# A change to a kernel

A Trainium2 kernel in raw Bass. Each change is traced through the code before it is run; then its result is given, and at the end why.

## The reference

~~~python
import numpy as np
import jax
import jax.numpy as jnp
def _softmax(x, axis=-1):
    return jax.nn.softmax(x, axis=axis)
def _gelu(x):
    return jax.nn.gelu(x, approximate=True)
def _silu(x):
    return jax.nn.silu(x)
def _sigmoid(x):
    return jax.nn.sigmoid(x)
def _layernorm(x, axis=-1, eps=1e-05):
    m = jnp.mean(x, axis=axis, keepdims=True)
    v = jnp.var(x, axis=axis, keepdims=True)
    return (x - m) / jnp.sqrt(v + eps)
def _scatter_add(tgt, idx, src, axis=0):
    return tgt.at[idx].add(src)
def _segment_sum(src, seg, n):
    return jax.ops.segment_sum(src, seg, n)
kernel_name = 'mk_prb_d1_jaxref_r8_953e90'
def setup_inputs(seed: int=0):
    np.random.seed(seed)
    _w = jnp.asarray
    def _L0_attn_setup():
        import math
        import jax, jax.numpy as jnp
        import numpy as np
        B, S, D, H = (4, 128, 128, 16)
        HD = D // H
        EPS = 1e-05
        def _sinusoidal_encodings(length, d):
            pos = jnp.arange(length, dtype=jnp.float32)
            inv_freq = 1.0 / 10000.0 ** (jnp.arange(0.0, d, 2.0) / d)
            angles = pos[:, None] * inv_freq[None, :]
            enc = jnp.zeros((length, d), dtype=jnp.float32)
            enc = enc.at[:, 0::2].set(jnp.sin(angles))
            enc = enc.at[:, 1::2].set(jnp.cos(angles))
            return enc
        def _relative_shift(emb):
            b, h, l1, l2 = emb.shape
            padded = jnp.concatenate([jnp.zeros((b, h, l1, 1), emb.dtype), emb], axis=-1)
            padded = padded.reshape(b, h, l2 + 1, l1)
            return padded[:, :, 1:, :].reshape(b, h, l1, l2)
        key = jax.random.key(seed)
        ks = jax.random.split(key, 12)
        s = 0.02
        inp = {'x': jax.random.normal(ks[0], (B, S, D), dtype=jnp.float32), 'Wq': jax.random.normal(ks[1], (D, D), dtype=jnp.float32) * s, 'bq': jnp.zeros((D,), jnp.float32), 'Wk': jax.random.normal(ks[2], (D, D), dtype=jnp.float32) * s, 'bk': jnp.zeros((D,), jnp.float32), 'Wv': jax.random.normal(ks[3], (D, D), dtype=jnp.float32) * s, 'bv': jnp.zeros((D,), jnp.float32), 'Wpos': jax.random.normal(ks[4], (D, D), dtype=jnp.float32) * s, 'Wf': jax.random.normal(ks[5], (D, D), dtype=jnp.float32) * s, 'bf': jnp.zeros((D,), jnp.float32), 'u': jax.random.normal(ks[6], (H, HD), dtype=jnp.float32) * s, 'v': jax.random.normal(ks[7], (H, HD), dtype=jnp.float32) * s, 'gamma': jnp.ones((D,), jnp.float32), 'beta': jnp.zeros((D,), jnp.float32)}
        return inp
    _L0_attn_in = _L0_attn_setup()
    def _L0_ffn_setup():
        import jax, jax.numpy as jnp
        import numpy as np
        B, T, D, F, E, TOPK = (4, 256, 128, 344, 8, 2)
        key = jax.random.key(seed)
        k1, k2, k3, k4 = jax.random.split(key, 4)
        x = jax.random.normal(k1, (B, T, D), dtype=jnp.float32)
        W13 = jax.random.normal(k2, (E, D, 2 * F), dtype=jnp.float32) * 0.02
        W2 = jax.random.normal(k3, (E, F, D), dtype=jnp.float32) * 0.02
        Wr = jax.random.normal(k4, (D, E), dtype=jnp.float32) * 0.02
        return {'x': x, 'W13': W13, 'W2': W2, 'Wr': Wr}
    _L0_ffn_in = _L0_ffn_setup()
    _d = {'L0_attn_x': _L0_attn_in['x'], 'L0_attn_Wq': _L0_attn_in['Wq'], 'L0_attn_bq': _L0_attn_in['bq'], 'L0_attn_Wk': _L0_attn_in['Wk'], 'L0_attn_bk': _L0_attn_in['bk'], 'L0_attn_Wv': _L0_attn_in['Wv'], 'L0_attn_bv': _L0_attn_in['bv'], 'L0_attn_Wpos': _L0_attn_in['Wpos'], 'L0_attn_Wf': _L0_attn_in['Wf'], 'L0_attn_bf': _L0_attn_in['bf'], 'L0_attn_u': _L0_attn_in['u'], 'L0_attn_v': _L0_attn_in['v'], 'L0_attn_gamma': _L0_attn_in['gamma'], 'L0_attn_beta': _L0_attn_in['beta'], 'L0_ffn_W13': _L0_ffn_in['W13'], 'L0_ffn_W2': _L0_ffn_in['W2'], 'L0_ffn_Wr': _L0_ffn_in['Wr']}
    _x0 = _d['L0_attn_x']
    _d['L0_attn_x'] = jax.random.normal(jax.random.fold_in(jax.random.key(seed), 1), (8, 512, 128), dtype=_x0.dtype)
    del _x0
    return _d
def reference(L0_attn_x, L0_attn_Wq, L0_attn_bq, L0_attn_Wk, L0_attn_bk, L0_attn_Wv, L0_attn_bv, L0_attn_Wpos, L0_attn_Wf, L0_attn_bf, L0_attn_u, L0_attn_v, L0_attn_gamma, L0_attn_beta, L0_ffn_W13, L0_ffn_W2, L0_ffn_Wr):
    def _L0_attn_ref(x, Wq, bq, Wk, bk, Wv, bv, Wpos, Wf, bf, u, v, gamma, beta):
        import math
        import jax, jax.numpy as jnp
        import numpy as np
        B, S, D, H = (4, 128, 128, 16)
        HD = D // H
        EPS = 1e-05
        def _sinusoidal_encodings(length, d):
            pos = jnp.arange(length, dtype=jnp.float32)
            inv_freq = 1.0 / 10000.0 ** (jnp.arange(0.0, d, 2.0) / d)
            angles = pos[:, None] * inv_freq[None, :]
            enc = jnp.zeros((length, d), dtype=jnp.float32)
            enc = enc.at[:, 0::2].set(jnp.sin(angles))
            enc = enc.at[:, 1::2].set(jnp.cos(angles))
            return enc
        def _relative_shift(emb):
            b, h, l1, l2 = emb.shape
            padded = jnp.concatenate([jnp.zeros((b, h, l1, 1), emb.dtype), emb], axis=-1)
            padded = padded.reshape(b, h, l2 + 1, l1)
            return padded[:, :, 1:, :].reshape(b, h, l1, l2)
        b, s, d = x.shape
        mu = jnp.mean(x, axis=-1, keepdims=True)
        var = jnp.mean((x - mu) ** 2, axis=-1, keepdims=True)
        xn = (x - mu) * jax.lax.rsqrt(var + EPS) * gamma + beta
        pe = _sinusoidal_encodings(s, d)
        q = (xn @ Wq + bq).reshape(b, s, H, HD)
        k = (xn @ Wk + bk).reshape(b, s, H, HD)
        val = (xn @ Wv + bv).reshape(b, s, H, HD)
        p = (pe @ Wpos).reshape(s, H, HD)
        AC = jnp.einsum('bihd,bjhd->bhij', q + u, k)
        BD = jnp.einsum('bihd,jhd->bhij', q + v, p)
        BD = _relative_shift(BD)
        attn = jax.nn.softmax((AC + BD) / math.sqrt(d), axis=-1)
        out = jnp.einsum('bhij,bjhd->bihd', attn, val).reshape(b, s, d)
        out = out @ Wf + bf
        return out
    def _L0_ffn_ref(x, W13, W2, Wr):
        import jax, jax.numpy as jnp
        import numpy as np
        B, T, D, F, E, TOPK = (4, 256, 128, 344, 8, 2)
        b, t, d = x.shape
        xf = x.reshape(-1, d)
        n = xf.shape[0]
        logits = xf @ Wr
        probs = jax.nn.softmax(logits, axis=-1)
        top_probs, top_idx = jax.lax.top_k(probs, TOPK)
        top_probs = top_probs / top_probs.sum(axis=-1, keepdims=True)
        cw = jnp.zeros((n, E), dtype=xf.dtype).at[jnp.arange(n)[:, None], top_idx].add(top_probs)
        out = jnp.zeros_like(xf)
        for e in range(E):
            x13 = xf @ W13[e]
            x1, x3 = jnp.split(x13, 2, axis=-1)
            h = jax.nn.silu(x1) * x3
            out = out + cw[:, e:e + 1] * (h @ W2[e])
        return out.reshape(b, t, d)
    x = L0_attn_x
    xn = _layernorm(x, axis=-1)
    x = x + _L0_attn_ref(xn, L0_attn_Wq, L0_attn_bq, L0_attn_Wk, L0_attn_bk, L0_attn_Wv, L0_attn_bv, L0_attn_Wpos, L0_attn_Wf, L0_attn_bf, L0_attn_u, L0_attn_v, L0_attn_gamma, L0_attn_beta) + _L0_ffn_ref(xn, L0_ffn_W13, L0_ffn_W2, L0_ffn_Wr)
    return x
_drawn_inputs = setup_inputs
def setup_inputs(seed=0):
    import zlib
    import numpy as np
    out = dict(_drawn_inputs(seed))
    spreads = {'L0_attn_bq': (0.0, 2.0),
     'L0_attn_bk': (0.0, 2.0),
     'L0_attn_bv': (0.0, 2.0),
     'L0_attn_bf': (0.0, 0.421),
     'L0_attn_gamma': (1.0, 0.6),
     'L0_attn_beta': (0.0, 0.8)}
    factors = {'L0_attn_Wq': 8.0,
     'L0_attn_Wk': 8.0,
     'L0_attn_Wv': 8.0,
     'L0_attn_Wpos': 24.894,
     'L0_attn_u': 64.0,
     'L0_attn_v': 64.0,
     'L0_ffn_W13': 8.0,
     'L0_ffn_W2': 8.0,
     'L0_ffn_Wr': 8.0}
    for name, (base, spread) in spreads.items():
        noise = np.random.default_rng([zlib.crc32(name.encode()), seed]).standard_normal(out[name].shape)
        drawn = base * np.exp(spread * noise) if base else spread * noise
        out[name] = jnp.asarray(drawn.astype(out[name].dtype))
    for name, factor in factors.items():
        out[name] = (out[name] * factor).astype(out[name].dtype)
    return out
~~~

## The kernel

This version passes the check below. Parts that the changes do not touch are left out, as marked.

~~~python
from contextlib import ExitStack
import concourse.bass as bass
from concourse import mybir
ALU = mybir.AluOpType
ACT = mybir.ActivationFunctionType
AX = mybir.AxisListType
F32 = mybir.dt.float32
F16 = mybir.dt.float16
ds = bass.ds
P = 128
EPS = 1e-5
TOPK = 2
def build(nc, x, Wq, bq, Wk, bk, Wv, bv, Wpos, Wf, bf, u, v, gamma, beta, W13, W2, Wr, peT, ident, sel, tri, out):
    B, S, D = x.shape
    H, HD = u.shape
    E, F, _ = W2.shape
    T = S // P
    GH = 4
    NG = H // GH
    N = B * NG
    U = GH * T
    FT = -(-F // P)
    FW = [min(P, F - P * f) for f in range(FT)]
    NU = B * E // N
    SCALE = 1.0 / float(D) ** 0.5
    SLOT = P // GH
    assert D == P and S == T * P and SLOT == 4 * HD and NU == 2 and E == 8 and NG == 4
    GATE_AT = {0: (0, 0), 2: (0, 1), 6: (0, 2), 8: (1, 0), 10: (1, 1), 14: (1, 2)}
    LINEAR_AT = {1: (0, 0), 5: (0, 1), 7: (0, 2), 9: (1, 0), 13: (1, 1), 15: (1, 2)}
    DOWN_AT = {3: (1, (0, 1)), 4: (1, (2, 3)), 11: (0, (0, 1)), 12: (0, (2, 3))}
    with ExitStack() as ctx:
        def sb(name, shape, dt=F32):
            return ctx.enter_context(nc.sbuf_tensor(name, shape, dt))
# ... lines 34 to 51 stand in the diff
        rs = sb("rs", [P, U])
        turned = sb("turned", [P, D])
# ... lines 54 to 83 stand in the diff
        cols = Pb_f[:, 3 * D:3 * D + 8]
# ... lines 85 to 91 left out
        rd2 = Pb_f[:, 3 * D + 120:3 * D + 120 + T]
# ... lines 93 to 106 stand in the diff
        def j_ring(su, f):
            return (FT * su + f) % 2
# ... lines 109 to 113 left out
        RA = 3
        LT, LL, LV = 2, 3, 4
        names = """pjT pjc pjm pja v_hi v_lo thi oc ou c_in w_in0 w_in1 x_in w13_hi w13_lo w2_hi w2_lo
# ... lines 117 to 120 left out
            ac bd bdev ttr ex_d t te pv rsd oev x1d x3d thd a_d h_d hhi hlo y accs
# ... lines 122 to 127 stand in the diff
        NCONST = 17
        block = ctx.enter_context(nc.Block())
        def ge(eng, name, value):
            if isinstance(value, int) and value < 1:
                return
            eng.wait_ge(s[name] if isinstance(name, str) else name, value)
        def met(eng):
            eng.sem_inc(s["met"], 1)
# ... lines 136 to 138 left out
        def _(sp):
# ... lines 140 to 143 left out
            for r, a in enumerate((bq, bk, u, v, gamma, beta)):
                a1 = a.rearrange("h d -> (h d)") if len(a.shape) == 2 else a
# ... lines 146 to 165 stand in the diff
                if not isinstance(n, int) or n > 0:
                    ge(sp, s_bdr[g], 16 * n)
                    met(sp)
                sp.dma_start(scratch[g].rearrange("(p w) -> p w", p=P),
                             bdw[:, g % 2, :, :].rearrange("p t s -> p (t s)")).then_inc(s_bdw[g % 2], 16)
            def read_scores(n, g):
                ge(sp, s_bdw[g % 2], 16 * (2 * n + g // 2 + 1))
                met(sp)
                ge(sp, "t", U * (n - 1) + T * (g + 1))
# ... lines 175 to 188 stand in the diff
                        read_scores(n, g + RA)
# ... lines 190 to 199 stand in the diff
                ge(sp, "pja", NG * (b + 1)) if b < B - 1 else ge(sp, "fo", 1)
                sp.dma_start(out[b].rearrange("(p t) d -> p (t d)", t=T),
                             acc[:, b, :, :].rearrange("p t d -> p (t d)")).then_inc(s_out, 16)
# ... lines 203 to 208 stand in the diff
                pool.tensor_copy(w13[:, 0, e, :], wstage[:, r, :]).then_inc(s["w13_hi"], 1)
                pool.tensor_copy(w2[:, 0, e, 0:FT - 1, :], w2stage[:, r, 0:FT - 1, :]).then_inc(s["w2_hi"], 1)
                pool.tensor_copy(w2[0:FW[-1], 0, e, FT - 1, :], w2stage[0:FW[-1], r, FT - 1, :]).then_inc(s["w2_hi"], 1)
                pool.wait_ge(s["w13_hi"], e + 1)
                pool.tensor_tensor(w13[:, 1, e, :], wstage[:, r, :], w13[:, 0, e, :], ALU.subtract).then_inc(s["w13_lo"], 1)
# ... lines 214 to 217 left out
                pool.tensor_tensor(w2[0:FW[-1], 1, e, FT - 1, :], w2stage[0:FW[-1], r, FT - 1, :],
                                   w2[0:FW[-1], 0, e, FT - 1, :], ALU.subtract).then_inc(s["w2_lo"], 1)
            for b in range(B):
# ... lines 221 to 237 stand in the diff
                pool.tensor_tensor(tmp[:, :, :], o[:, :, 0, :], o[:, :, 1, :], ALU.add).then_inc(s["ou"], 1)
# ... lines 239 to 252 left out
            def body(n, first=False, project=False):
                for i in range(U):
                    if i in LINEAR_AT:
                        split_hidden(n, *LINEAR_AT[i])
                    if i == LV and not first:
                        norm_heads(n - 1)
                    if i == GATHER_AT and project:
                        gather_tile(n)
# ... lines 261 to 273 left out
        def _(act):
# ... lines 275 to 277 left out
            act.activation(pT_h, bank[2][:, :], ACT.Copy).then_inc(s["p_hi"], 1)
            for g in range(NG):
                act.wait_ge(s["p_rep"], g + 1)
                act.activation(pall[:, g, :], bank[3 + g % 2][:, :], ACT.Copy).then_inc(s["p_all"], 1)
# ... lines 282 to 294 stand in the diff
                    ins = act.activation(v_part(b, c, 0), v_rows(c), ACT.Copy)
                ins.then_inc(s["v_hi"], 1)
            def batch(b, r, first=False):
# ... lines 298 to 308 stand in the diff
                act.activation(x2T[:, r, :].rearrange("p (q t) -> p q t", t=T),
                               bank[1][:, :].rearrange("p (t q) -> p q t", t=T),
                               ACT.Identity, bias=cols[:, 5:6], scale=cols[:, 4:5]).then_inc(s["x2Tc"], 1)
# ... lines 312 to 314 left out
            batch(1, 1)
# ... lines 316 to 331 stand in the diff
                    ge(act, s_bdw[g % 2], 16 * (2 * n + g // 2))
                ge(act, "bd", U * n + i + 1)
                act.activation(bdw[:, g % 2, t, 1:S + 1], bd_ps[:, :], ACT.Copy).then_inc(s["bdev"], 1)
# ... lines 335 to 340 left out
            def evac_hi(n, i):
# ... lines 342 to 344 left out
                act.activation(PTh[:, i % 2, :], tp_ps[i % 2][:, :], ACT.Copy).then_inc(s["thi"], 1)
            def gate(n, su, f):
                j = NU * FT * n + FT * su + f
                w = FW[f]
# ... lines 349 to 365 stand in the diff
                    elif not first:
                        evac_hi(n - 1, U + i - LT)
                    if i == TURN_AT and project:
                        evac_turned(n)
            def evac_turned(n):
# ... lines 371 to 390 stand in the diff
            ge(act, "fT", 1)
            act.activation(lastT, bank[0][:, :], ACT.Copy).then_inc(s["fTc"], 1)
        @block.tensor
        def _(pe):
            pe.wait_ge(s["c_in"], 16 * 18)
            pe.transpose(misc[:, 0:7], rows, idf[0:7, 0:7]).then_inc(s["rowsT"], 1)
            pe.matmul(bank[2][:, :], wp_sb, pe_sb, start=True, stop=True).then_inc(s["p_mm"], 1)
            pe.wait_ge(s["p_hi"], 1)
            pe.wait_ge(s["p_lo"], 1)
# ... lines 400 to 406 stand in the diff
            def batch(b, r):
                pe.wait_ge(s["nrm1"], b + 1)
                ge(pe, "xlo", b)
                for t in range(T):
                    mm = pe.transpose(bank[0][:, t * P:(t + 1) * P], xn1[:, r, t, :],
# ... lines 412 to 415 left out
                for t in range(T):
                    mm = pe.transpose(bank[1][:, t * P:(t + 1) * P], xn2[:, r, t, :],
                                      idf[:, :])
                mm.then_inc(s["x2Tm"], 1)
# ... lines 420 to 426 stand in the diff
                for c in range(T):
                    mm = pe.matmul(bank[5][:, c * D:(c + 1) * D],
                                   x2T[:, r, c * P:(c + 1) * P], wv_sb, start=True, stop=True)
                mm.then_inc(s["qkv"], 1)
                pe.wait_ge(s["xlo"], b + 1)
                terms = hi_lo_terms(4)
                for t in range(T):
                    for m, (a, w) in enumerate(terms):
                        mm = pe.matmul(misc[:, ds((b * T + t) * E, E)],
                                       xnT[:, a, ds(b, 1), t * P:(t + 1) * P].rearrange("p a s -> p (a s)"),
                                       wr_l if w else wr_h, start=(m == 0), stop=(m == 3))
                mm.then_inc(s["lgm"], 1)
            batch(0, 0)
            batch(1, 1)
# ... lines 441 to 478 stand in the diff
            def transposes(n, i):
# ... lines 480 to 482 left out
                for c in range(T):
                    mm = pe.transpose(tp_ps[i % 2][:, c * P:(c + 1) * P], bdr[:, i // T, i % T, c * P:(c + 1) * P], idf[:, :])
                mm.then_inc(s["t"], 1)
            def weighted_v(n, i):
# ... lines 487 to 492 left out
                for m, (c, pt) in enumerate(steps):
                    mm = pe.matmul(misc[:, i * 2 * HD:(i + 1) * 2 * HD], pt[:, i % 2, c * P:(c + 1) * P],
                                   vv[:, ds(n, 1), c, g, :, :].rearrange("p a k d -> p (a k d)"),
                                   start=(m == 0), stop=(m == len(steps) - 1))
                mm.then_inc(s["pv"], 1)
            def hidden(n, su, f, linear):
                j = NU * FT * n + FT * su + f
# ... lines 500 to 507 stand in the diff
                                   w13[:, wp, ds(e, 1), o + P * f:o + P * f + w].rearrange("p a m -> p (a m)"),
                                   xnT[:, xp, ds(b, 1), :].rearrange("p a s -> p (a s)"),
                                   start=(m == 0), stop=(m == 2))
                mm.then_inc(s[done], 1)
            def down(n, su, t):
                y = T * (NU * n + su) + t
                e = n // NG
# ... lines 515 to 526 stand in the diff
            def turn_tile(n):
                ge(pe, "gath", n - NG + 1)
                ge(pe, "accs", T * NU * n)
                pe.transpose(y_ps[:, 0:P], turned[:, :], idf[:, :]).then_inc(s["pjT"], 1)
# ... lines 531 to 537 stand in the diff
                        position_scores(n + 1, i)
                    if i >= LV:
                        weighted_v(n, i - LV)
                    elif not first:
                        weighted_v(n - 1, U + i - LV)
                    if i >= LT:
                        transposes(n, i - LT)
                    elif not first:
                        transposes(n - 1, U + i - LT)
                    if project and i == TURN_AT:
                        turn_tile(n)
                    if project and i == PROJECT_AT:
# ... lines 550 to 561 stand in the diff
                        hidden(n, *LINEAR_AT[i], linear=True)
                    su, tiles = DOWN_AT.get(i, (0, ()))
# ... lines 564 to 585 stand in the diff
                if i - LT < U:
# ... lines 587 to 590 left out
            for t in range(T):
                mm = pe.transpose(bank[0][:, t * P:(t + 1) * P], last[:, t, :], idf[:, :])
# ... lines 593 to 599 left out
        def _(dve):
# ... lines 601 to 621 left out
            def normed(b, src, dst, mv, sd, rd, s_sd, s_rd, s_nrm):
                ge(dve, s_sd, b + 1)
                V.reciprocal(rd, sd).then_inc(s[s_rd], 1)
                ge(dve, s_rd, b + 1)
                for t in range(T):
                    ins = V.tensor_scalar(dst(t), src(t), mv[:, t, 0:1], rd[:, t:t + 1], ALU.subtract, ALU.mult)
# ... lines 628 to 646 stand in the diff
                                bank[5][:, :].rearrange("p (c d) -> p c d", c=T),
                                bv_bc.unsqueeze(1).broadcast_to([P, T, D]), ALU.add).then_inc(s["v_c"], 1)
# ... lines 649 to 653 left out
            def batch(b, r, first=False):
# ... lines 655 to 658 left out
                normed(b, x0, x1, mv1, sd1, rd1, "sd", "rd", "nrm1")
# ... lines 660 to 670 stand in the diff
            batch(1, 1)
# ... lines 672 to 686 stand in the diff
                chain[0] += 1
                dve.wait_ge(s["selq"], chain[0])
            dve.wait_ge(s["lgm"], B)
# ... lines 690 to 706 left out
            step(V.reciprocal(rden, den))
# ... lines 708 to 717 stand in the diff
                ge(dve, "ac", k + 1)
# ... lines 719 to 748 left out
                V.tensor_tensor(h, h, x3_ps[0:w, :], ALU.mult).then_inc(s["h_d"], 1)
# ... lines 750 to 758 left out
            def add_experts(n, i, first):
                su, tiles = DOWN_AT.get(i, (0, ()))
# ... lines 761 to 763 left out
            def add_tile(n):
                ge(dve, "pjm", n - NG + 1)
# ... lines 766 to 785 stand in the diff
                        times_linear(n, *LINEAR_AT[i - 1])
                    if i == 0 and not first:
                        times_linear(n - 1, *LINEAR_AT[U - 1])
# ... lines 789 to 802 stand in the diff
            times_linear(N - 1, *LINEAR_AT[U - 1])
# ... lines 804 to 813 left out
def shape_constants(S, D, H, HD, E):
# ... lines 815 to 817 left out
    angles = pos[:, None] * inv_freq[None, :].astype(np.float32)
# ... lines 819 to 834 stand in the diff
    import concourse.bacc as _bacc
# ... lines 836 to 840 left out
    B, S, D = given['L0_attn_x'].shape
    H, HD = given['L0_attn_u'].shape
    E = given['L0_ffn_Wr'].shape[1]
# ... lines 844 to 851 left out
~~~

## The check

Each version is built for the chip and then run in the instruction-level simulator with its race detector on. The run must end, and the outputs must be finite and agree with the reference within bounds. A version can fail by a data race, a semaphore race, a deadlock, NaN or inf, wrong values, a read of memory that it has not written, or a refusal by the build. The simulator fills memory that was never written with NaN and refuses most reads of bytes that still belong to an earlier tile. The race detector takes semaphore waits and drains, with what follows from them, as order. Queue order serves between TensorE's matmuls and transposes, except in the row-tile case below; on another engine it does not order a compute instruction's write after an earlier compute instruction's read, whatever the distance. It also counts as data races, when nothing orders them, two engines on one PSUM bank and 32-partition quadrant, reads included; two matmuls from different row tiles of one tiling mode into one bank and quadrant; and two Pool instructions in which different Q7 cores both read or both write the same 16 partitions, the cores being counted from each operand's start partition. A wait on an engine's compute instruction covers its earlier compute instructions. Most reads of SBUF or PSUM bytes last written under another tensor's name are refused, padding included.

## Change 1, to the kernel above

~~~diff
--- before.py
+++ after.py
@@ -34,18 +34,19 @@
         def sem(name):
             return ctx.enter_context(nc.semaphore(name))
         scratch = nc.dram_tensor("scratch", [GH, S * (S + 1)], F32).ap()
+        records = nc.dram_tensor("records", [GH + B * H, SLOT, 3, S], F16).ap()
         acc = sb("acc", [P, B, T, D])
         xnT = sb("xnT", [P, 2, B, S], F16)
-        quT = sb("quT", [P, 2, B, S], F16)
-        qvT = sb("qvT", [P, 2, B, S], F16)
-        kT = sb("kT", [P, 2, B, S], F16)
+        quT = sb("quT", [P, 2, 2, S], F16)
+        qvT = sb("qvT", [P, 2, 2, S], F16)
+        kT = sb("kT", [P, 2, 2, S], F16)
         heads = sb("heads", [P, N, U * HD])
         vv = heads[:, :, :].bitcast(F16).rearrange("p n (c g k d) -> p n c g k d", c=T, g=GH, k=2)
         w13 = sb("w13", [P, 2, E, 2 * F], F16)
         w2 = sb("w2", [P, 2, E, FT, D], F16)
         pall = sb("pall", [P, NG, S], F16)
         idf = sb("idf", [P, P])
-        selb = sb("selb", [P, 2, 2, NG, P], F16)
+        selb = sb("selb", [P, 2, NG, P], F16)
         cw = sb("cw", [P, B * T, E])
         wf_sb = sb("wf_sb", [P, D])
         sums = sb("sums", [P, 2, U])
@@ -54,30 +55,30 @@
         nmax = sb("nmax", [P, U])
         bdr = sb("bdr", [P, GH, T, S])
         bdw = sb("bdw", [P, 2, T, S + 1])
-        qus = sb("qus", [P, S], F16)
-        qvs = sb("qvs", [P, S], F16)
-        ks = sb("ks", [P, S], F16)
+        slots = sb("slots", [P, 3, S], F16)
+        qus, ks, qvs = (slots[:, j, :] for j in range(3))
         ps = sb("ps", [P, S], F16)
         PTh = sb("PTh", [P, 2, S], F16)
         PTl = sb("PTl", [P, 2, S], F16)
         tmp = sb("tmp", [P, U, HD])
         ob = sb("ob", [P, U * 2 * HD])
         hb = sb("hb", [P, 2, S])
-        hh = sb("hh", [P, FT, S], F16)
-        hl = sb("hl", [P, FT, S], F16)
+        hh = sb("hh", [P, 2, FT, S], F16)
+        hl = sb("hl", [P, 2, FT, S], F16)
+        stage = sb("stage", [P, 4 * F + 2 * FT * D])
+        small = sb("small", [P, 2 * S])
         bank = [ctx.enter_context(nc.psum_tensor(f"bank{i}", [P, 512], F32)) for i in range(8)]
         ac_ps, y_ps, bd_ps, tp_ps, x1_ps, x3_ps, misc = bank[0], bank[1], bank[2], bank[3:5], bank[5], bank[6], bank[7]
         bdr_f = bdr[:, :, :, :].rearrange("p a t s -> p (a t s)")
         xn1 = bdr_f[:, 0:2 * S].rearrange("p (r t d) -> p r t d", r=2, t=T)
         xn2 = bdr_f[:, 2 * S:4 * S].rearrange("p (r t d) -> p r t d", r=2, t=T)
         x2T = bdr_f[:, 4 * S:6 * S].rearrange("p (r s) -> p r s", r=2)
-        bdw_f = bdw[:, :, :, :].rearrange("p a t s -> p (a t s)")
-        wstage = bdw_f[:, 0:2 * 2 * F].rearrange("p (r f) -> p r f", r=2)
-        w2stage = bdw_f[:, 4 * F:4 * F + 2 * FT * D].rearrange("p (r f d) -> p r f d", r=2, f=FT)
+        wstage = stage[:, 0:2 * 2 * F].rearrange("p (r f) -> p r f", r=2)
+        w2stage = stage[:, 4 * F:4 * F + 2 * FT * D].rearrange("p (r f d) -> p r f d", r=2, f=FT)
         Sb_f = bdr_f[:, 6 * S:8 * S]
         wq_sb, wk_sb, wv_sb, wp_sb = (Sb_f[:, i * D:(i + 1) * D] for i in range(4))
         pe_sb = Sb_f[:, 4 * D:4 * D + S]
-        Pb_f = bdr_f[:, 8 * S:10 * S]
+        Pb_f = small[:, :]
         rows = Pb_f[0:7, 0:D]
         bv_bc = Pb_f[:, D:2 * D]
         bf_bc = Pb_f[:, 2 * D:3 * D]
@@ -93,14 +94,14 @@
         tri_sb = Pb_f[:, 4 * D:4 * D + E * E].rearrange("p (e j) -> p e j", j=E)
         BT = B * T
         lg = Pb_f[:, 5 * D:5 * D + BT * E].rearrange("p (i e) -> p i e", e=E)
-        wr_h = qus[:, 0:E]
-        wr_l = qus[:, E:2 * E]
-        pT_h, pT_l = qvs[:, :], ks[:, :]
+        wr_h = ps[:, 0:E]
+        wr_l = ps[:, E:2 * E]
+        pT_h, pT_l = PTh[:, 0, :], PTl[:, 0, :]
         mx = hb[:, 0, 0:BT]
         den = hb[:, 0, 64:64 + BT]
         rden = hb[:, 0, 128:128 + BT]
         rank = hb[:, 1, 0:BT * E].rearrange("p (i e) -> p i e", e=E)
-        cmp1 = bdr_f[:, 4 * S:4 * S + BT * E * E].rearrange("p (i e j) -> p i e j", e=E, j=E)
+        cmp1 = bdr_f[:, 8 * S:8 * S + BT * E * E].rearrange("p (i e j) -> p i e j", e=E, j=E)
         cmp2 = bdr_f[:, 12 * S:12 * S + BT * E * E].rearrange("p (i e j) -> p i e j", e=E, j=E)
         last = bdr[:, 0, 0, :].rearrange("p (t d) -> p t d", t=T)
         lastT = bdr[:, 0, 1, :]
@@ -122,6 +123,8 @@
             met gath fT fTc fy fo""".split()
         s = {n: sem(n) for n in names}
         s_bdw = [sem("bd_written0"), sem("bd_written1")]
+        s_rec = [sem("records_written0"), sem("records_written1")]
+        s_slot = [sem(f"slot{g}_loaded") for g in range(GH)]
         s_bdr = [sem(f"bd_read{g}") for g in range(GH)]
         s_out = sem("out_written")
         s_w = [s["w_in0"], s["w_in1"]]
@@ -146,20 +149,57 @@
                 sp.dma_start(rows[r:r + 1, :], a1.rearrange("(a d) -> a d", a=1)).then_inc(s["c_in"], 16)
             sp.dma_start(rows[6:7, :], bq.rearrange("(a d) -> a d", a=1)).then_inc(s["c_in"], 16)
             for dst, a in ((wq_sb, Wq), (wk_sb, Wk), (wv_sb, Wv), (wp_sb, Wpos), (wf_sb[:, :], Wf), (wr_f, Wr),
-                           (pe_sb, peT), (idf[:, :], ident), (selb[:, :, :, :, :], sel)):
+                           (pe_sb, peT), (idf[:, :], ident), (selb[:, :, :, :], sel)):
                 sp.dma_start(dst, a).then_inc(s["c_in"], 16)
             sp.dma_start(bv_bc, bv.partition_broadcast(P)).then_inc(s["c_in"], 16)
             sp.dma_start(bf_bc, bf.partition_broadcast(P)).then_inc(s["c_in"], 16)
             sp.dma_start(tri_sb.rearrange("p e j -> p (e j)"), tri.partition_broadcast(P)).then_inc(s["mask"], 16)
             sp.wait_ge(s["x_in"], 16)
             load_x(1, B)
-            for e in range(E):
-                r = e % 2
+            def load_expert(e, r):
                 ge(sp, "w2_lo", e - 1)
-                sp.dma_start(wstage[:, r, :], W13[e]).then_inc(s_w[r], 16)
+                if not isinstance(e, int):
+                    met(sp)
+                sp.dma_start(wstage[:, r, :], W13[e] if isinstance(e, int) else
+                             W13[ds(e, 1)].rearrange("a p f -> p (a f)")).then_inc(s_w[r], 16)
+                w2_e = W2[ds(e, 1)].rearrange("a f d -> (a f) d")
                 sp.dma_start(w2stage[:, r, 0:FT - 1, :],
-                             W2[e, 0:(FT - 1) * P, :].rearrange("(f p) d -> p f d", p=P)).then_inc(s_w[r], 16)
-                sp.dma_start(w2stage[0:FW[-1], r, FT - 1, :], W2[e, (FT - 1) * P:F, :]).then_inc(s_w[r], 16)
+                             w2_e[0:(FT - 1) * P, :].rearrange("(f p) d -> p f d", p=P)).then_inc(s_w[r], 16)
+                sp.dma_start(w2stage[0:FW[-1], r, FT - 1, :], w2_e[(FT - 1) * P:F, :]).then_inc(s_w[r], 16)
+            def write_records(b, r):
+                for name, j, src, ahead, parts in (("qv_lo", 0, quT, GH, (0, 0, 1, 1)), ("qv_lo", 2, qvT, 0, (0, 0, 1, 1)),
+                                                   ("k_lo", 1, kT, GH, (0, 1, 0, 1))):
+                    ge(sp, name, b + 1)
+                    if not isinstance(b, int):
+                        met(sp)
+                    for c, part in enumerate(parts):
+                        sp.dma_start(records[ds(b * H + ahead, H), HD * c:HD * (c + 1), j, :],
+                                     src[:, part, r, :]).then_inc(s_rec[r], 16)
+            for r in range(2):
+                load_expert(r, r)
+            for r in range(2):
+                write_records(r, r)
+                load_expert(2 + r, r)
+            with sp.Fori(1, B // 2 - 1) as i:
+                for r in range(2):
+                    write_records(2 * i + r, r)
+                    load_expert(2 * i + 2 + r, r)
+            for r in range(2):
+                write_records(B - 2 + r, r)
+            def load_slot(n, g):
+                if not isinstance(n, int) or n >= 0:
+                    ge(sp, "bd", U * n + T * (g + 1))
+                    met(sp)
+                rows_g = slice(SLOT * g, SLOT * (g + 1))
+                known = isinstance(n, int)
+                j0, j1 = 2 if known and n < 0 else 0, 2 if known and n == N - 1 else 3
+                sp.dma_start(slots[rows_g, j0:j1, :],
+                             records[ds((n + 1) * GH + g, 1), :, j0:j1, :].rearrange("a r j s -> (a r) j s")
+                             ).then_inc(s_slot[g], 16)
+                if j1 == 3:
+                    m = (n + 1) % NG
+                    sp.dma_start(ps[rows_g, :], pall[rows_g, ds(m, 1), :].rearrange("p a s -> p (a s)")
+                                 ).then_inc(s_slot[g], 16)
             def write_scores(n, g):
                 ge(sp, "bdev", U * n + T * (g + 1))
                 met(sp)
@@ -175,14 +215,21 @@
                 met(sp)
                 sp.dma_start(bdr[:, g, :, :].rearrange("p t s -> p (t s)"),
                              scratch[g, S:S * (S + 1)].rearrange("(p w) -> p w", p=P)).then_inc(s_bdr[g], 16)
-            ge(sp, "w2_lo", E)
+            sp.wait_ge(s["p_all"], NG)
+            sp.wait_ge(s["lgm"], B)
+            for r in range(2):
+                ge(sp, s_rec[r], 16 * 12 * B // 2)
             for g in range(GH):
+                load_slot(-1, g)
+            for g in range(GH):
+                load_slot(0, g)
                 write_scores(0, g)
             ge(sp, "x2Tm", B)
             read_scores(0, 0)
+            ge(sp, "qkv", 3 * B)
+            read_scores(0, 1)
             ge(sp, "cwd", 1)
-            for g in range(1, RA):
-                read_scores(0, g)
+            read_scores(0, 2)
             def body(n, last):
                 for g in range(GH):
                     if g + RA < GH:
@@ -190,10 +237,12 @@
                     elif not last:
                         read_scores(n + 1, g + RA - GH)
                     if not last:
+                        load_slot(n + 1, g)
                         write_scores(n + 1, g)
             body(0, False)
-            with sp.Fori(1, N - 1) as n:
+            with sp.Fori(1, N - 2) as n:
                 body(n, False)
+            body(N - 2, False)
             body(N - 1, True)
             for b in range(B):
                 ge(sp, "accs", T * (NU * NG * (E - 1) + b + 1))
@@ -203,6 +252,7 @@
             sp.wait_ge(s_out, 16 * B)
         @block.gpsimd
         def _(pool):
+            pool.memset(bdw[:, :, :, 0:1], 0.0).then_inc(s["zc"], 1)
             for e in range(E):
                 r = e % 2
                 pool.wait_ge(s_w[r], 48 * (e // 2 + 1))
@@ -221,17 +271,15 @@
                 pool.wait_ge(s["nrm1"], b + 1)
                 pool.tensor_tensor(acc[:, b, :, :], acc[:, b, :, :],
                                    bf_bc.unsqueeze(1).broadcast_to([P, T, D]), ALU.add).then_inc(s["accd"], 1)
-            pool.wait_ge(s["w2_lo"], E)
-            pool.memset(bdw[:, :, :, 0:1], 0.0).then_inc(s["zc"], 1)
             def split_hidden(n, su, f):
                 j = NU * FT * n + FT * su + f
                 w = FW[f]
                 ge(pool, "h_d", j + 1)
-                ge(pool, "y", T * (NU * n + su))
+                ge(pool, "y", T * (NU * (n - 1) + su + 1))
                 met(pool)
-                pool.tensor_copy(hh[0:w, f, :], hb[0:w, j_ring(su, f), :]).then_inc(s["hhi"], 1)
+                pool.tensor_copy(hh[0:w, su, f, :], hb[0:w, j_ring(su, f), :]).then_inc(s["hhi"], 1)
                 ge(pool, "hhi", j + 1)
-                pool.tensor_tensor(hl[0:w, f, :], hb[0:w, j_ring(su, f), :], hh[0:w, f, :], ALU.subtract).then_inc(s["hlo"], 1)
+                pool.tensor_tensor(hl[0:w, su, f, :], hb[0:w, j_ring(su, f), :], hh[0:w, su, f, :], ALU.subtract).then_inc(s["hlo"], 1)
             def norm_heads(n):
                 ge(pool, "oc", n + 1)
                 o = ob[:, :].rearrange("p (i k d) -> p i k d", k=2, d=HD)
@@ -282,13 +330,17 @@
             act.wait_ge(s["cols_s"], 2)
             def of_batch(a, b):
                 return a[:, 0, ds(b, 1), :].rearrange("p a s -> p (a s)")
-            def high_q(b):
+            def high_q(b, r):
+                if isinstance(b, int):
+                    ge(act, s_rec[r], 16 * 12 * (b // 2))
+                else:
+                    ge(act, s_rec[r], 8 * 12 * (b - r))
                 ge(act, "qkv", 3 * b + 1)
-                act.activation(of_batch(quT, b), bank[3][:, :], ACT.Identity, bias=cols[:, 6:7]).then_inc(s["qu_hi"], 1)
-                act.activation(of_batch(qvT, b), bank[3][:, :], ACT.Identity, bias=cols[:, 7:8]).then_inc(s["qv_hi"], 1)
-            def high_k(b):
+                act.activation(quT[:, 0, r, :], bank[3][:, :], ACT.Identity, bias=cols[:, 6:7]).then_inc(s["qu_hi"], 1)
+                act.activation(qvT[:, 0, r, :], bank[3][:, :], ACT.Identity, bias=cols[:, 7:8]).then_inc(s["qv_hi"], 1)
+            def high_k(b, r):
                 ge(act, "qkv", 3 * b + 2)
-                act.activation(of_batch(kT, b), bank[4][:, :], ACT.Identity, bias=cols[:, 1:2]).then_inc(s["k_hi"], 1)
+                act.activation(kT[:, 0, r, :], bank[4][:, :], ACT.Identity, bias=cols[:, 1:2]).then_inc(s["k_hi"], 1)
             def high_v(b):
                 ge(act, "v_c", b + 1)
                 for c in range(T):
@@ -298,11 +350,11 @@
                 ge(act, "ve", b + 1)
                 act.activation(sd1, sd1, ACT.Sqrt).then_inc(s["sd"], 1)
                 if not first:
-                    high_q(b - 1)
+                    high_q(b - 1, 1 - r)
                 ge(act, "ve2", b + 1)
                 act.activation(sd2, sd2, ACT.Sqrt).then_inc(s["sd2"], 1)
                 if not first:
-                    high_k(b - 1)
+                    high_k(b - 1, 1 - r)
                 ge(act, "x1T", b + 1)
                 act.activation(of_batch(xnT, b), bank[0][:, :], ACT.Copy).then_inc(s["xhi"], 1)
                 ge(act, "x2Tm", b + 1)
@@ -316,16 +368,9 @@
             with act.Fori(1, B // 2) as i:
                 for r in range(2):
                     batch(2 * i + r, r)
-            high_q(B - 1)
-            high_k(B - 1)
+            high_q(B - 1, 1)
+            high_k(B - 1, 1)
             high_v(B - 1)
-            def evac_qv(n):
-                ge(act, "qrep", n + 1)
-                act.activation(qvs[:, :].rearrange("p (t q) -> p t q", t=T),
-                               bd_ps[:, :].rearrange("p (q t) -> p t q", t=T), ACT.Copy).then_inc(s["qvs_r"], 1)
-            def evac_k(n):
-                ge(act, "krep", n + 1)
-                act.activation(ks[:, :], x3_ps[:, :], ACT.Copy).then_inc(s["ks_r"], 1)
             def evac_scores(n, i):
                 g, t = divmod(i, T)
                 if t == 0:
@@ -349,17 +394,12 @@
                 ge(act, "x1d", j + 1)
                 ge(act, "hlo", j - 1)
                 act.activation(hb[0:w, j_ring(su, f), :], x1_ps[0:w, :], ACT.Tanh, scale=0.5).then_inc(s["thd"], 1)
-            def body(n, first, last, ahead=True, project=False):
+            def body(n, first, last, project=False):
                 for i in range(U):
                     if not last:
                         evac_scores(n + 1, i)
                     if i - 1 in GATE_AT:
                         gate(n, *GATE_AT[i - 1])
-                    if i == U - 1 and not last:
-                        ge(act, "ac", U * (n + 1))
-                        evac_k(n + 1)
-                        if ahead:
-                            evac_qv(n + 2)
                     softmax_exp(n, i)
                     if i >= LT:
                         evac_hi(n, i - LT)
@@ -371,20 +411,17 @@
                 ge(act, "pjT", n - NG + 1)
                 act.activation(turned[:, :], y_ps[:, 0:P], ACT.Copy).then_inc(s["pjc"], 1)
             act.wait_ge(s["zc"], 1)
-            evac_qv(0)
             for i in range(U):
                 if i == T:
                     act.wait_ge(s["route"], 1)
                     act.activation(lg, lg, ACT.Exp).then_inc(s["ex"], 1)
                 evac_scores(0, i)
-            evac_k(0)
-            evac_qv(1)
             body(0, True, False)
             with act.Fori(1, NG) as n:
                 body(n, False, False)
             with act.Fori(NG, N - 2) as n:
                 body(n, False, False, project=True)
-            body(N - 2, False, False, ahead=False, project=True)
+            body(N - 2, False, False, project=True)
             body(N - 1, False, True, project=True)
             for i in range(U - LT, U):
                 evac_hi(N - 1, i)
@@ -400,7 +437,7 @@
             for g in range(NG):
                 ge(pe, "p_all", g - 1)
                 for part, src in enumerate((pT_h, pT_l)):
-                    mm = pe.matmul(bank[3 + g % 2][:, :], selb[:, 1, part, g, :], src, start=(part == 0), stop=(part == 1))
+                    mm = pe.matmul(bank[3 + g % 2][:, :], selb[:, part, g, :], src, start=(part == 0), stop=(part == 1))
                 mm.then_inc(s["p_rep"], 1)
             pe.wait_ge(s["p_all"], NG)
             pe.wait_ge(s["wr_lo"], 1)
@@ -420,7 +457,8 @@
                 pe.wait_ge(s["x2Tc"], b + 1)
                 xt = x2T[:, r, :]
                 ge(pe, "qv_lo", b)
-                pe.matmul(bank[3][:, :], wq_sb, xt, start=True, stop=True).then_inc(s["qkv"], 1)
+                pe.matmul(bank[3][:, :].rearrange("p (t q) -> p t q", t=T), wq_sb,
+                          xt.rearrange("p (q t) -> p t q", t=T), start=True, stop=True).then_inc(s["qkv"], 1)
                 ge(pe, "k_lo", b)
                 pe.matmul(bank[4][:, :], wk_sb, xt, start=True, stop=True).then_inc(s["qkv"], 1)
                 ge(pe, "v_c", b)
@@ -441,38 +479,17 @@
             with pe.Fori(1, B // 2) as i:
                 for r in range(2):
                     batch(2 * i + r, r)
-            pe.wait_ge(s["qv_lo"], B)
-            def replicate(dst, src, pattern, n):
-                for part in range(2):
-                    mm = pe.matmul(dst[:, :], selb[:, pattern, part, ds(n % NG, 1), :].rearrange("p a m -> p (a m)"),
-                                   src[:, part, ds(n // NG, 1), :].rearrange("p a s -> p (a s)"),
-                                   start=(part == 0), stop=(part == 1))
-                return mm
-            def rep_qv(n):
-                if not isinstance(n, int) or n > 0:
-                    ge(pe, "bdev", U * n)
-                replicate(bd_ps, qvT, 0, n).then_inc(s["qrep"], 1)
-            def rep_qu(n):
-                if not isinstance(n, int) or n > 0:
-                    ge(pe, "accs", T * (NU * n - 1))
-                replicate(y_ps, quT, 0, n).then_inc(s["vrep"], 1)
-            def rep_k(n):
-                if not isinstance(n, int) or n > 0:
-                    ge(pe, "h_d", NU * FT * n - 1)
-                replicate(x3_ps, kT, 1, n).then_inc(s["krep"], 1)
             def position_scores(n, i):
                 g, t = divmod(i, T)
-                if i == 0:
-                    ge(pe, "qvs_r", n + 1)
-                    ge(pe, "ps_r", n + 1)
+                if t == 0:
+                    ge(pe, s_slot[g], 32 * (n + 1))
                 ge(pe, "bdev", U * n + i)
                 r = slice(SLOT * g, SLOT * (g + 1))
                 pe.matmul(bd_ps[:, :], qvs[r, t * P:(t + 1) * P], ps[r, :], start=True, stop=True).then_inc(s["bd"], 1)
             def content_scores(n, i):
                 g, t = divmod(i, T)
-                if i == 0:
-                    ge(pe, "qus_r", n + 1)
-                    ge(pe, "ks_r", n + 1)
+                if t == 0:
+                    ge(pe, s_slot[g], 32 * N + 16 if isinstance(n, int) and n == N - 1 else 32 * (n + 2))
                 ge(pe, "ttr", U * n + i)
                 r = slice(SLOT * g, SLOT * (g + 1))
                 pe.matmul(ac_ps[:, :], qus[r, t * P:(t + 1) * P], ks[r, :], start=True, stop=True).then_inc(s["ac"], 1)
@@ -500,8 +517,6 @@
                 w = FW[f]
                 dst, o, free, done = (x3_ps, F, "h_d", "x3d") if linear else (x1_ps, 0, "a_d", "x1d")
                 ge(pe, free, j)
-                if linear and (su, f) == LINEAR_AT[U - 1] and not (isinstance(n, int) and n == N - 1):
-                    ge(pe, "ks_r", n + 2)
                 e, b = n // NG, NU * (n % NG) + su
                 for m, (wp, xp) in enumerate(hi_lo_terms(3)):
                     mm = pe.matmul(dst[0:w, :],
@@ -515,12 +530,11 @@
                 if t == 0:
                     ge(pe, "hlo", FT * (NU * n + su) + FT)
                     ge(pe, "accs", T * (NU * n + su))
-                    ge(pe, "qus_r", N if isinstance(n, int) and n + su >= N else n + su + 1)
                 o = t * D
                 steps = [(f, hp, wp) for f in range(FT) for hp, wp in hi_lo_terms(3)]
                 for m, (f, hp, wp) in enumerate(steps):
                     w = FW[f]
-                    h = (hl if hp else hh)[0:w, f, t * P:(t + 1) * P]
+                    h = (hl if hp else hh)[0:w, su, f, t * P:(t + 1) * P]
                     mm = pe.matmul(y_ps[:, o:o + D], h, w2[0:w, wp, ds(e, 1), f, :].rearrange("p a d -> p (a d)"),
                                    start=(m == 0), stop=(m == len(steps) - 1))
                 mm.then_inc(s["y"], 1)
@@ -531,7 +545,7 @@
             def project_tile(n):
                 ge(pe, "pjc", n - NG + 1)
                 pe.matmul(y_ps[:, 0:D], turned[:, :], wf_sb[:, :], start=True, stop=True).then_inc(s["pjm"], 1)
-            def body(n, first, last, ahead=True, project=False):
+            def body(n, first, last, project=False):
                 for i in range(U):
                     content_scores(n, i)
                     if not last:
@@ -550,12 +564,6 @@
                         project_tile(n)
                     if project and i == min(k for k in DOWN_AT if k > PROJECT_AT):
                         ge(pe, "pja", n - NG + 1)
-                    if i == U - 2 and not last:
-                        rep_qu(n + 1)
-                    if i == U - 1 and not last:
-                        rep_k(n + 1)
-                        if ahead:
-                            rep_qv(n + 2)
                     if i in GATE_AT:
                         hidden(n, *GATE_AT[i], linear=False)
                     if i in LINEAR_AT:
@@ -564,22 +572,18 @@
                     for t in tiles:
                         if not (su and first):
                             down(n - su, su, t)
-            rep_qv(0)
             for i in range(U):
                 position_scores(0, i)
             pe.wait_ge(s["lgc"], 1)
             pe.wait_ge(s["v_lo"], B)
             pe.wait_ge(s["k_lo"], B)
             pe.wait_ge(s["w2_lo"], E)
-            rep_qu(0)
-            rep_k(0)
-            rep_qv(1)
             body(0, True, False)
             with pe.Fori(1, NG) as n:
                 body(n, False, False)
             with pe.Fori(NG, N - 2) as n:
                 body(n, False, False, project=True)
-            body(N - 2, False, False, ahead=False, project=True)
+            body(N - 2, False, False, project=True)
             body(N - 1, False, True, project=True)
             for i in range(U, U + LV):
                 weighted_v(N - 1, i - LV)
@@ -628,19 +632,19 @@
                 ins.then_inc(s[s_nrm], 1)
             def low(b, name, dst, src, hi, bias, after):
                 ge(dve, after, b + 1)
-                one = lambda a: a[:, ds(b, 1), :].rearrange("p a s -> p (a s)")
                 if bias is None:
-                    V.tensor_tensor(one(dst), src, one(hi), ALU.subtract).then_inc(s[name], 1)
+                    V.tensor_tensor(dst, src, hi, ALU.subtract).then_inc(s[name], 1)
                 else:
-                    V.scalar_tensor_tensor(out=one(dst), in0=src, scalar=bias, in1=one(hi), op0=ALU.add,
+                    V.scalar_tensor_tensor(out=dst, in0=src, scalar=bias, in1=hi, op0=ALU.add,
                                            op1=ALU.subtract).then_inc(s[name], 1)
             def low_x(b):
-                low(b, "xlo", xnT[:, 1], bank[0][:, :], xnT[:, 0], None, "xhi")
-            def low_q(b):
-                low(b, "qu_lo", quT[:, 1], bank[3][:, :], quT[:, 0], cols[:, 6:7], "qv_hi")
-                low(b, "qv_lo", qvT[:, 1], bank[3][:, :], qvT[:, 0], cols[:, 7:8], "qv_hi")
-            def low_k_v(b):
-                low(b, "k_lo", kT[:, 1], bank[4][:, :], kT[:, 0], cols[:, 1:2], "k_hi")
+                x_lo, x_hi = (xnT[:, k, ds(b, 1), :].rearrange("p a s -> p (a s)") for k in (1, 0))
+                low(b, "xlo", x_lo, bank[0][:, :], x_hi, None, "xhi")
+            def low_q(b, r):
+                low(b, "qu_lo", quT[:, 1, r, :], bank[3][:, :], quT[:, 0, r, :], cols[:, 6:7], "qv_hi")
+                low(b, "qv_lo", qvT[:, 1, r, :], bank[3][:, :], qvT[:, 0, r, :], cols[:, 7:8], "qv_hi")
+            def low_k_v(b, r):
+                low(b, "k_lo", kT[:, 1, r, :], bank[4][:, :], kT[:, 0, r, :], cols[:, 1:2], "k_hi")
                 ge(dve, "qkv", 3 * b + 3)
                 ge(dve, "v_lo", b)
                 V.tensor_tensor(hb[:, 0, :].rearrange("p (c d) -> p c d", c=T),
@@ -660,11 +664,11 @@
                 ge(dve, "nrm1", b + 1)
                 row_stats(b, x1, mv2, sd2, "st2", "ag2", "ve2", "nrm2")
                 if not first:
-                    low_q(b - 1)
+                    low_q(b - 1, 1 - r)
                 normed(b, x1, x2, mv2, sd2, rd2, "sd2", "rd2", "nrm2")
                 low_x(b)
                 if not first:
-                    low_k_v(b - 1)
+                    low_k_v(b - 1, 1 - r)
                     low_v(b - 1)
             batch(0, 0, first=True)
             dve.wait_ge(s["x_in"], 32)
@@ -672,15 +676,9 @@
             with dve.Fori(1, B // 2) as i:
                 for r in range(2):
                     batch(2 * i + r, r)
-            low_q(B - 1)
-            low_k_v(B - 1)
+            low_q(B - 1, 1)
+            low_k_v(B - 1, 1)
             low_v(B - 1)
-            def copy_p(n):
-                ge(dve, "p_all", NG)
-                if not isinstance(n, int) or n > 0:
-                    ge(dve, "bd", U * n)
-                V.tensor_copy(ps[:, :], pall[:, ds(n % NG, 1), :].rearrange("p a s -> p (a s)")).then_inc(s["ps_r"], 1)
-            copy_p(0)
             chain = [0]
             def step(ins):
                 ins.then_inc(s["selq"], 1)
@@ -708,10 +706,6 @@
             V.tensor_tensor(cw[:, :, :], rank, rden.unsqueeze(2).broadcast_to([P, BT, E]), ALU.mult).then_inc(s["cwd"], 1)
             dve.wait_ge(s["accd"], B)
             dve.wait_ge(s["cwd"], 1)
-            def evac_qu(n):
-                ge(dve, "vrep", n + 1)
-                V.tensor_copy(qus[:, :].rearrange("p (t q) -> p t q", t=T),
-                              y_ps[:, :].rearrange("p (q t) -> p t q", t=T)).then_inc(s["qus_r"], 1)
             def add_scores(n, i):
                 g, t = divmod(i, T)
                 k = U * n + i
@@ -766,20 +760,16 @@
                 ge(dve, "accs", T * NU * n)
                 a = acc[:, ds(n // NG - 1, 1), ds(n % NG, 1), :].rearrange("p a t d -> p (a t d)")
                 V.tensor_tensor(a, a, y_ps[:, 0:D], ALU.add).then_inc(s["pja"], 1)
-            def body(n, first, last, ahead=True, project=False):
+            def body(n, first, last, project=False):
                 for i in range(U):
                     if i < U:
                         add_scores(n, i)
-                        if i == U - 1 and not last:
-                            evac_qu(n + 1)
                         if i >= LL:
                             evac_T(n, i - LL)
                         elif not first:
                             evac_T(n - 1, U + i - LL)
                         if i == LV - 1 and not first:
                             evac_out(n - 1)
-                        if i == U - 1 and ahead and not last:
-                            copy_p(n + 2)
                     if i - 1 in GATE_AT:
                         silu2(n, *GATE_AT[i - 1])
                     if i - 1 in LINEAR_AT:
@@ -789,14 +779,12 @@
                     if i - 1 == PROJECT_AT and project:
                         add_tile(n)
                     add_experts(n, i - 1, first)
-            evac_qu(0)
-            copy_p(1)
             body(0, True, False)
             with dve.Fori(1, NG) as n:
                 body(n, False, False)
             with dve.Fori(NG, N - 2) as n:
                 body(n, False, False, project=True)
-            body(N - 2, False, False, ahead=False, project=True)
+            body(N - 2, False, False, project=True)
             body(N - 1, False, True, project=True)
             for i in range(U - LL, U):
                 evac_T(N - 1, i)
@@ -819,16 +807,15 @@
     pe = np.zeros((S, D), np.float32)
     pe[:, 0::2] = np.sin(angles)
     pe[:, 1::2] = np.cos(angles)
-    sel = np.zeros((H, HD, 2, 2, H // 4, 4, 4, HD), np.float16)
+    sel = np.zeros((H, HD, 2, H // 4, 4, 4, HD), np.float16)
     for h in range(H):
         for d in range(HD):
-            for pattern, parts in enumerate(((0, 0, 1, 1), (0, 1, 0, 1))):
-                for copy, part in enumerate(parts):
-                    sel[h, d, pattern, part, h // 4, h % 4, copy, d] = 1.0
+            for copy, part in enumerate((0, 1, 0, 1)):
+                sel[h, d, part, h // 4, h % 4, copy, d] = 1.0
     tri = np.tril(np.ones((E, E), np.float32), -1)
     return {
         "peT": np.ascontiguousarray(pe.T), "ident": np.eye(128, dtype=np.float32),
-        "sel": sel.reshape(H * HD, 2, 2, H // 4, 128), "tri": tri.reshape(-1),
+        "sel": sel.reshape(H * HD, 2, H // 4, 128), "tri": tri.reshape(-1),
     }
 def kernel(**inputs):
     import numpy as _np
~~~

### Trace

1. The diff, hunk by hunk.
   - Buffers: DRAM `records` [132, 32, 3, 512] is new. quT/qvT/kT shrink to rings of 2. selb loses a pattern. qus/ks/qvs become `slots`. hh/hl gain a `su` axis. `stage` and `small` take what aliased bdw and bdr group 2. wr_h/wr_l move to ps, pT_h/pT_l to PTh/PTl, and cmp1 to 8S..12S.
   - Semaphores: s_rec[2] and s_slot[4].
   - SP: load_expert, write_records and load_slot; the first read_scores waits change.
   - Pool: the bdw memset moves first; split_hidden waits differently.
   - ACT: high_q/high_k index the ring; evac_qv/evac_k go.
   - PE: q matmul views are permuted; replicate and rep_* go; new score waits.
   - DVE: low takes direct APs; copy_p/evac_qu go.
   - Host: sel is reshaped.

2. Space. Constants: B=8, S=512, N=32, U=16, T=4, GH=4, FT=3. quT, qvT and kT drop from 16 KiB to 4 KiB each and selb by 2 KiB, saving 38 KiB. hh/hl add 6 KiB, `stage` 4*(1376+768)=8576 bytes, `small` 4 KiB. SBUF use falls. Pb_f's highest printed view is lg, ending at 640+256=896 of 1024.

3. Do record contents match the old replication? qu and k of head h go to record b*16+h+4, qv to b*16+h. `records[ds((n+1)*GH+g, 1), ...]` then gives qu/k of n and qv of n+1. Load -1 takes only j=2 at records 0..3, which exist. Load N-1 reads 128..131 with j 0..1, and b=7 with ahead 4 ends at 132. Parts (0,0,1,1) for q and (0,1,0,1) for k match the old patterns. No unwritten byte is read.

4. Is the destination of write_records legal? It is [16, 8, 512] in DRAM against a [128, 512] SBUF source. Element counts agree, h*8+d matches partition order, and the SBUF side steps partitions only in dim 0, as the Trainium skill's DMA page requires. That page also lets the two sides have different dims, though whether the builder takes unequal shapes is not printed. This remains a small risk.

5. Query order. Old evacuation moved column q*T+t to t*P+q. Now the matmul output view "p (t q) -> p t q" receives xt "p (q t) -> p t q", giving the same permutation. ACT and DVE evacuate bank 3 straight, so `qus[r, t*P:(t+1)*P]` picks the same queries.

6. Ring reuse in setup. Does high_q overwrite data still being stored? Twelve DMAs of 16 make 192 per batch. high_q(2) waits s_rec[0] for 192. In the Fori, b=2i-1, r=1: 96*(2i-2) is 0, 192, 384 for i=1..3, and high_q(7,1) waits 576. high_k follows on ACT, and the low halves wait qv_hi or k_hi. SP issues the stores after qv_lo or k_lo b+1, which cover both halves. Each batch's count completes before its successor of that parity can start, so partial counts cannot mix. Final totals are 4*192=768, equal to 16*12*B/2.

7. Can SP, ACT and Pool now block each other? SP loads experts 0,1, then records 0, expert 2 (w2_lo 1), records 1, expert 3, then i=1,2 load experts 4..7, then records 6,7. Pool's expert loop waits on s_w and itself, so it advances. ACT reaching batch 3 needs only records already due. Batch x loads precede all this on SP. No cycle.

8. Slot counts. Load -1 gives 32 per group and each later load 32 until N-1, which gives 16. position(n) needs load n-1: 32*(n+1). content(n) needs 32*(n+2), and for n=31, 32*32+16=1040, the exact total. Load n waits bd 16n+4(g+1). That position matmul is the last reader of qv/ps for n, and content(n-1, 4g+3) precedes it on PE, so qu/k are free too. The PE wait at t=0 also orders the previous DMA write into the slot.

9. Slot deadlock? In the prologue, load_slot(0,2) needs bd 12. ACT's tile i=8 needs s_bdw[0] 16 from write_scores(0,0), already issued. In steady state load_slot(n+1,g) waits on bd, which is weaker than bdev at the same count in the following write_scores. content(n,4g) needs a load issued one body earlier. Bounds: body 0, Fori 1..29, body 30 loads N-1 with a known integer, body 31 loads none.

10. Aliases in bdr. read_scores(0,1) overwrites x2T and the weights in group 1. It waits qkv 24, and PE's qkv matmuls are the last readers. cmp1 now fills group 2 and cmp2 group 3; read_scores(0,2) waits cwd, and group 3 follows it on SP. Group 0 keeps the x2Tm wait.

11. Moved small aliases. ps is overwritten only after lgm 8, so wr_h/wr_l readers are done. PTh is written by evac_hi after ACT waited p_rep 4. PTl's DVE writer comes after a transpose on PE, which is later than p_rep. bdw's memset no longer shares bytes with stage, and ACT keeps its zc wait.

12. Removed waits and PSUM. bd_ps (bank 2) starts fresh after p_hi/p_lo. y_ps (bank 1) was evacuated at x2Tc. x3_ps (bank 6) has no earlier printed user. tp_ps (banks 3,4): `pe.wait_ge(s["qv_lo"], B)` is gone, but k_lo 8 follows qv_lo 8 on DVE. Could ACT's gate now overwrite hb while DVE reads rden? softmax_exp(0,0), whose lines are left out, must consume add_scores, and that follows cwd; the gate comes at i=1.

13. hh/hl reuse. split for (n,su) waits y 4*(2(n-1)+su+1), the end of down(n-1,su). For n=1: su=0 waits 4, su=1 waits 8. down(0,1) runs at i=3,4 of n=1, before the su=1 split at i=9, and n=0 gives values below 1. PE reads the same su plane.

14. No fault is found. The riskiest new access is the load_slot overwrite of live slots, closed by `ge(sp, "bd", U * n + T * (g + 1))` with the content-before-position order on PE. Remaining doubt sits with the unequal-shape store into `records`. The forecast is a pass.

Verdict before the run: it passes the check (chance of passing: 77 in 100).

### Result

The version passed the check.

## Why change 1 passed

A near version produced NaN or inf:

~~~text
NonfiniteError: records has 16384 nan elements, 33.33333333333333%
~~~

From that version to this one:

~~~diff
--- before.py
+++ after.py
@@ -241,6 +241,7 @@
                         write_scores(n + 1, g)
             body(0, False)
-            with sp.Fori(1, N - 1) as n:
+            with sp.Fori(1, N - 2) as n:
                 body(n, False)
+            body(N - 2, False)
             body(N - 1, True)
             for b in range(B):
~~~

The easiest place to break is the last slot load. `write_records` stores `qvT` at plane 2 with `ahead` 0, so plane 2 is written only for records 0 to 127. `quT` and `kT` go in with `ahead` `GH`, so records 128 to 131 hold planes 0 and 1 only. Load N-1 reads exactly those four records.

`load_slot` drops plane 2 there through `known and n == N - 1`, where `known` is `isinstance(n, int)`. That test works only if the caller passes a Python integer. `with sp.Fori(1, N - 2) as n:` stops at 29, and `body(N - 2, False)` then calls `load_slot` with the integer 31.

The near version ran the loop to `N - 1`. At n = 30 the loop register made `known` false, so j1 was 3 and plane 2 was read unwritten. The numbers match one such load: 32*3*512 = 49152 elements, of which 32*512 = 16384, or 33.33 %, are plane 2. The message names `records` but not the DMA; likely it is the first group's load of N-1.

The deciding rule is the check's: unwritten memory holds NaN. By the code, no `position_scores` call uses that extra plane. That load would also issue the `ps` copy, a second DMA of 16 on `s_slot[g]`, so the wait of `content_scores` for `32 * N + 16` would no longer prove that the slots have landed; what a chip would show is not known (not run).

The trace in hindsight. The forecast was right. Steps 3 and 9 decided it together: step 3 limits load N-1 to records 128 to 131 "with j 0..1", and step 9 adds that body 30 "loads N-1 with a known integer". Step 14 names the overwrite of live slots as the riskiest access instead of this one, though the line quoted there does close that overwrite. The pass settles step 4's doubt, at the build and in the simulator: the store of a [128, 512] source into a [16, 8, 512] view of `records` is accepted. Step 12 rested on the left-out lines of `softmax_exp`, and step 11's claim about the writer of `PTl` on left-out lines too.

To carry over. When a boundary case is chosen by `isinstance(n, int)`, check that the trip needing it is peeled out of the `Fori`, and compare the records each boundary load reads with the planes actually stored there.
